# Rebalancing of the one-hot scaling, the store path of the hidden rows, the slow-path multiply counts and the final normalisation loop

A Trainium2 kernel in raw Bass, reviewed for correctness before it was run.

## The reference

~~~python
import numpy as np
import jax
import jax.numpy as jnp
def _softmax(x, axis=-1):
    return jax.nn.softmax(x, axis=axis)
def _gelu(x):
    return jax.nn.gelu(x, approximate=True)
def _silu(x):
    return jax.nn.silu(x)
def _sigmoid(x):
    return jax.nn.sigmoid(x)
def _layernorm(x, axis=-1, eps=1e-05):
    m = jnp.mean(x, axis=axis, keepdims=True)
    v = jnp.var(x, axis=axis, keepdims=True)
    return (x - m) / jnp.sqrt(v + eps)
def _scatter_add(tgt, idx, src, axis=0):
    return tgt.at[idx].add(src)
def _segment_sum(src, seg, n):
    return jax.ops.segment_sum(src, seg, n)
kernel_name = 'mk_gps_d1_gnn_r8_b8b90d'
def setup_inputs(seed: int=0):
    np.random.seed(seed)
    _w = jnp.asarray
    def _rec_inputs():
        import jax
        import jax.numpy as jnp
        _gk = jax.random.key(seed)
        x = -0.0003713 + 1 * jax.random.normal(jax.random.fold_in(_gk, 1), (6250, 256), jnp.float32)
        _s = jax.random.randint(jax.random.fold_in(_gk, 2), (100000,), 0, 6250, jnp.int32)
        _d = jax.random.randint(jax.random.fold_in(_gk, 3), (100000,), 0, 6250, jnp.int32)
        _loop = jnp.arange(6250, dtype=jnp.int32)
        src = jnp.concatenate([_s, _d, _loop])
        dst = jnp.concatenate([_d, _s, _loop])
        _o = jnp.argsort(dst, stable=True)
        src = src[_o]
        dst = dst[_o]
        edge_weight = jax.random.uniform(jax.random.fold_in(_gk, 12), (206250,), jnp.float32, 0.0, 0.999998)
        return (x, src, dst, edge_weight)
    x, src, dst, edge_weight = _rec_inputs()
    def _L0_gnn_setup():
        import jax, jax.numpy as jnp
        import numpy as np
        N_NODES = 6250
        N_EDGES = 37500
        D = 256
        EPS = 1e-12
        def _gcn_layer(x, W, b, src, dst, norm, n_nodes):
            xt = x @ W
            msg = xt[src] * norm[:, None]
            agg = jax.ops.segment_sum(msg, dst, num_segments=n_nodes)
            return jax.nn.relu(agg + b)
        key = jax.random.key(seed)
        ks = jax.random.split(key, 10)
        h5_all = jax.random.normal(ks[0], (N_NODES, D), dtype=jnp.float32)
        edge_index = jax.random.randint(ks[1], (2, N_EDGES), 0, N_NODES, dtype=jnp.int64)
        edge_weight = jax.random.uniform(ks[2], (N_EDGES,), dtype=jnp.float32)
        s = 1.0 / np.sqrt(D)
        W6 = jax.random.normal(ks[3], (D, D), dtype=jnp.float32) * s
        b6 = jnp.zeros((D,), dtype=jnp.float32)
        W7 = jax.random.normal(ks[4], (D, D), dtype=jnp.float32) * s
        b7 = jnp.zeros((D,), dtype=jnp.float32)
        Wp = jax.random.normal(ks[5], (D, D), dtype=jnp.float32) * s
        bp = jnp.zeros((D,), dtype=jnp.float32)
        return {'h5_all': h5_all, 'edge_index': edge_index, 'edge_weight': edge_weight, 'W6': W6, 'b6': b6, 'W7': W7, 'b7': b7, 'Wp': Wp, 'bp': bp}
    _L0_gnn_all = _L0_gnn_setup()
    _L0_gnn_in = {k: v for k, v in _L0_gnn_all.items() if k in ('W6', 'b6', 'W7', 'b7', 'Wp', 'bp')}
    del _L0_gnn_all
    def _L0_mix_setup():
        import jax, jax.numpy as jnp
        import numpy as np
        import math
        EMBED = 256
        HEADS = 4
        HEAD_DIM = EMBED // HEADS
        OUT_DIM = 256
        LN_EPS = 1e-05
        def _qkv_init(key):
            spread = math.sqrt(3.0 / EMBED)
            gain, delta = (0.01, 0.01)
            w = jax.random.uniform(key, (EMBED, EMBED), minval=-spread, maxval=spread) * gain
            return w + delta * jnp.eye(EMBED, dtype=w.dtype)
        def _layer_norm(x, g, b):
            mu = jnp.mean(x, axis=-1, keepdims=True)
            var = jnp.mean(jnp.square(x - mu), axis=-1, keepdims=True)
            return (x - mu) * jax.lax.rsqrt(var + LN_EPS) * g + b
        def _split_heads(x, B, S):
            return x.reshape(B, S, HEADS, HEAD_DIM).transpose(0, 2, 1, 3)
        key = jax.random.key(seed)
        ks = jax.random.split(key, 6)
        seq = jax.random.normal(ks[0], (4, 1024, EMBED), dtype=jnp.float32)
        wq = _qkv_init(ks[1])
        wk = _qkv_init(ks[2])
        wv = _qkv_init(ks[3])
        bound = 1.0 / math.sqrt(EMBED)
        wo = jax.random.uniform(ks[4], (OUT_DIM, EMBED), minval=-bound, maxval=bound)
        bo = jax.random.uniform(ks[5], (OUT_DIM,), minval=-bound, maxval=bound)
        ln_k_g = jnp.ones((HEAD_DIM,), jnp.float32)
        ln_k_b = jnp.zeros((HEAD_DIM,), jnp.float32)
        ln_v_g = jnp.ones((HEAD_DIM,), jnp.float32)
        ln_v_b = jnp.zeros((HEAD_DIM,), jnp.float32)
        return {'seq': seq, 'wq': wq, 'wk': wk, 'wv': wv, 'wo': wo, 'bo': bo, 'ln_k_g': ln_k_g, 'ln_k_b': ln_k_b, 'ln_v_g': ln_v_g, 'ln_v_b': ln_v_b}
    _L0_mix_all = _L0_mix_setup()
    _L0_mix_in = {k: v for k, v in _L0_mix_all.items() if k in ('wq', 'wk', 'wv', 'wo', 'bo', 'ln_k_g', 'ln_k_b', 'ln_v_g', 'ln_v_b')}
    del _L0_mix_all
    def _L0_ffn_setup():
        import math
        import jax, jax.numpy as jnp
        import numpy as np
        CAPACITY_FACTOR = 1.25
        TOP_K = 2
        LN_EPS = 1e-05
        def _layer_norm(x, gamma, beta):
            mu = jnp.mean(x, axis=-1, keepdims=True)
            var = jnp.var(x, axis=-1, keepdims=True)
            return (x - mu) * jax.lax.rsqrt(var + LN_EPS) * gamma + beta
        key = jax.random.key(seed)
        ks = jax.random.split(key, 4)
        B, S, D, F, E = (8, 512, 256, 512, 8)
        x = jax.random.normal(ks[0], (B, S, D), dtype=jnp.float32)
        Wr = jax.random.normal(ks[1], (D, E), dtype=jnp.float32) / np.sqrt(D)
        br = jnp.zeros((E,), jnp.float32)
        W1 = jax.random.normal(ks[2], (E, D, F), dtype=jnp.float32) / np.sqrt(D)
        b1 = jnp.zeros((E, F), jnp.float32)
        W2 = jax.random.normal(ks[3], (E, F, D), dtype=jnp.float32) / np.sqrt(F)
        b2 = jnp.zeros((E, D), jnp.float32)
        gamma = jnp.ones((D,), jnp.float32)
        beta = jnp.zeros((D,), jnp.float32)
        return {'x': x, 'Wr': Wr, 'br': br, 'W1': W1, 'b1': b1, 'W2': W2, 'b2': b2, 'gamma': gamma, 'beta': beta}
    _L0_ffn_all = _L0_ffn_setup()
    _L0_ffn_in = {k: v for k, v in _L0_ffn_all.items() if k in ('Wr', 'br', 'W1', 'b1', 'W2', 'b2', 'gamma', 'beta')}
    del _L0_ffn_all
    return {'x': x, 'src': src, 'dst': dst, 'edge_weight': edge_weight, 'L0_gnn_W6': _L0_gnn_in['W6'], 'L0_gnn_b6': _L0_gnn_in['b6'], 'L0_gnn_W7': _L0_gnn_in['W7'], 'L0_gnn_b7': _L0_gnn_in['b7'], 'L0_gnn_Wp': _L0_gnn_in['Wp'], 'L0_gnn_bp': _L0_gnn_in['bp'], 'L0_mix_wq': _L0_mix_in['wq'], 'L0_mix_wk': _L0_mix_in['wk'], 'L0_mix_wv': _L0_mix_in['wv'], 'L0_mix_wo': _L0_mix_in['wo'], 'L0_mix_bo': _L0_mix_in['bo'], 'L0_mix_ln_k_g': _L0_mix_in['ln_k_g'], 'L0_mix_ln_k_b': _L0_mix_in['ln_k_b'], 'L0_mix_ln_v_g': _L0_mix_in['ln_v_g'], 'L0_mix_ln_v_b': _L0_mix_in['ln_v_b'], 'L0_ffn_Wr': _L0_ffn_in['Wr'], 'L0_ffn_br': _L0_ffn_in['br'], 'L0_ffn_W1': _L0_ffn_in['W1'], 'L0_ffn_b1': _L0_ffn_in['b1'], 'L0_ffn_W2': _L0_ffn_in['W2'], 'L0_ffn_b2': _L0_ffn_in['b2'], 'L0_ffn_gamma': _L0_ffn_in['gamma'], 'L0_ffn_beta': _L0_ffn_in['beta']}
def reference(x, src, dst, edge_weight, L0_gnn_W6, L0_gnn_b6, L0_gnn_W7, L0_gnn_b7, L0_gnn_Wp, L0_gnn_bp, L0_mix_wq, L0_mix_wk, L0_mix_wv, L0_mix_wo, L0_mix_bo, L0_mix_ln_k_g, L0_mix_ln_k_b, L0_mix_ln_v_g, L0_mix_ln_v_b, L0_ffn_Wr, L0_ffn_br, L0_ffn_W1, L0_ffn_b1, L0_ffn_W2, L0_ffn_b2, L0_ffn_gamma, L0_ffn_beta):
    import jax
    import jax.numpy as jnp
    def _L0_gnn_ref(h5_all, edge_index, edge_weight, W6, b6, W7, b7, Wp, bp):
        import jax, jax.numpy as jnp
        import numpy as np
        N_NODES = 6250
        N_EDGES = 37500
        D = 256
        EPS = 1e-12
        def _gcn_layer(x, W, b, src, dst, norm, n_nodes):
            xt = x @ W
            msg = xt[src] * norm[:, None]
            agg = jax.ops.segment_sum(msg, dst, num_segments=n_nodes)
            return jax.nn.relu(agg + b)
        src, dst = (edge_index[0], edge_index[1])
        deg_out = jax.ops.segment_sum(edge_weight, src, num_segments=N_NODES)
        deg_in = jax.ops.segment_sum(edge_weight, dst, num_segments=N_NODES)
        norm = edge_weight * jax.lax.rsqrt(deg_out[src] * deg_in[dst] + EPS)
        h6 = _gcn_layer(h5_all, W6, b6, src, dst, norm, N_NODES)
        h7 = _gcn_layer(h6, W7, b7, src, dst, norm, N_NODES)
        out = h7 @ Wp + bp
        return out
    def _L0_mix_ref(seq, wq, wk, wv, wo, bo, ln_k_g, ln_k_b, ln_v_g, ln_v_b):
        import jax, jax.numpy as jnp
        import numpy as np
        import math
        EMBED = 256
        HEADS = 4
        HEAD_DIM = EMBED // HEADS
        OUT_DIM = 256
        LN_EPS = 1e-05
        def _qkv_init(key):
            spread = math.sqrt(3.0 / EMBED)
            gain, delta = (0.01, 0.01)
            w = jax.random.uniform(key, (EMBED, EMBED), minval=-spread, maxval=spread) * gain
            return w + delta * jnp.eye(EMBED, dtype=w.dtype)
        def _layer_norm(x, g, b):
            mu = jnp.mean(x, axis=-1, keepdims=True)
            var = jnp.mean(jnp.square(x - mu), axis=-1, keepdims=True)
            return (x - mu) * jax.lax.rsqrt(var + LN_EPS) * g + b
        def _split_heads(x, B, S):
            return x.reshape(B, S, HEADS, HEAD_DIM).transpose(0, 2, 1, 3)
        B, S, _ = seq.shape
        q = _split_heads(seq @ wq.T, B, S)
        k = _split_heads(seq @ wk.T, B, S)
        v = _split_heads(seq @ wv.T, B, S)
        k = _layer_norm(k, ln_k_g, ln_k_b)
        v = _layer_norm(v, ln_v_g, ln_v_b)
        kv = jnp.einsum('bhsd,bhse->bhde', k, v) / S
        ga = jnp.einsum('bhsd,bhde->bhse', q, kv)
        ga = ga.transpose(0, 2, 1, 3).reshape(B, S, EMBED)
        return ga @ wo.T + bo
    def _L0_ffn_ref(x, Wr, br, W1, b1, W2, b2, gamma, beta):
        import math
        import jax, jax.numpy as jnp
        import numpy as np
        CAPACITY_FACTOR = 1.25
        TOP_K = 2
        LN_EPS = 1e-05
        def _layer_norm(x, gamma, beta):
            mu = jnp.mean(x, axis=-1, keepdims=True)
            var = jnp.var(x, axis=-1, keepdims=True)
            return (x - mu) * jax.lax.rsqrt(var + LN_EPS) * gamma + beta
        B, S, D = x.shape
        E = Wr.shape[1]
        N = B * S
        K = TOP_K
        logits = jnp.mean(x, axis=1) @ Wr + br
        routing_weights = jax.nn.softmax(logits, axis=-1)
        capacity = float(math.ceil(N * CAPACITY_FACTOR / E))
        expected_loads = routing_weights.sum(axis=0) * (N / B)
        scale = jnp.where(expected_loads > capacity, capacity / expected_loads, 1.0)
        routing_weights = jax.nn.softmax(routing_weights * scale, axis=-1)
        rw_tok = jnp.broadcast_to(routing_weights[:, None, :], (B, S, E)).reshape(N, E)
        top_w, top_i = jax.lax.top_k(rw_tok, K)
        top_w = jax.nn.softmax(top_w, axis=-1)
        xf = x.reshape(N, D)
        h = jax.nn.gelu(jnp.einsum('nd,edf->enf', xf, W1) + b1[:, None, :], approximate=False)
        y = jnp.einsum('enf,efd->end', h, W2) + b2[:, None, :]
        w_dense = jnp.zeros((N, E), x.dtype).at[jnp.arange(N)[:, None], top_i].add(top_w)
        out = jnp.einsum('ne,end->nd', w_dense, y).reshape(B, S, D)
        out = _layer_norm(out + x, gamma, beta)
        return out
    edge_index = jnp.stack([src, dst])
    xn = _layernorm(x, axis=-1)
    x = x + _L0_gnn_ref(xn, edge_index, edge_weight, L0_gnn_W6, L0_gnn_b6, L0_gnn_W7, L0_gnn_b7, L0_gnn_Wp, L0_gnn_bp) + _L0_mix_ref(xn[None], L0_mix_wq, L0_mix_wk, L0_mix_wv, L0_mix_wo, L0_mix_bo, L0_mix_ln_k_g, L0_mix_ln_k_b, L0_mix_ln_v_g, L0_mix_ln_v_b)[0]
    x = x + _L0_ffn_ref(_layernorm(x, axis=-1)[None], L0_ffn_Wr, L0_ffn_br, L0_ffn_W1, L0_ffn_b1, L0_ffn_W2, L0_ffn_b2, L0_ffn_gamma, L0_ffn_beta)[0]
    return x
_drawn_inputs = setup_inputs
def setup_inputs(seed=0):
    import zlib
    import numpy as np
    out = dict(_drawn_inputs(seed))
    spreads = {'L0_gnn_b6': (0.0, 0.609),
     'L0_gnn_b7': (0.0, 0.324),
     'L0_gnn_bp': (0.0, 0.1),
     'L0_mix_ln_k_g': (1.0, 0.6),
     'L0_mix_ln_k_b': (0.0, 0.8),
     'L0_mix_ln_v_g': (1.0, 0.6),
     'L0_mix_ln_v_b': (0.0, 0.8),
     'L0_ffn_br': (0.0, 0.1),
     'L0_ffn_b1': (0.0, 0.371),
     'L0_ffn_b2': (0.0, 0.505),
     'L0_ffn_gamma': (1.0, 0.2),
     'L0_ffn_beta': (0.0, 0.314)}
    factors = {'edge_weight': 23.547,
     'L0_gnn_W6': 8.212,
     'L0_mix_wq': 8.0,
     'L0_mix_wk': 8.0,
     'L0_mix_wv': 8.0,
     'L0_mix_wo': 8.0,
     'L0_mix_bo': 4.349,
     'L0_ffn_Wr': 8.0}
    for name, (base, spread) in spreads.items():
        noise = np.random.default_rng([zlib.crc32(name.encode()), seed]).standard_normal(out[name].shape)
        drawn = base * np.exp(spread * noise) if base else spread * noise
        out[name] = jnp.asarray(drawn.astype(out[name].dtype))
    for name, factor in factors.items():
        out[name] = (out[name] * factor).astype(out[name].dtype)
    return out
~~~

## The kernel before

This version passed the check below.

Parts that the change does not touch are left out, as marked.

~~~python
import concourse.bass as bass
from concourse import mybir
from contextlib import ExitStack
N = 6250
D = 256
E = 206250
NE = 8
F = 512
CAPACITY = 977.0
P = 128
W = 32
QT = 4
R = 125
NT = N // R
HI = -(-N // P)
AW = max(HI * P, N + W)
TR = -(-E // P)
ND = 18
KT = 30
GR = 6
GT = GR * QT
NG = -(-(TR - KT * ND) // GT)
NQ = NG * GR
NR = NG * QT
T = KT * ND + QT * NQ
TS = QT * NQ
TD = KT * ND
PD = 14
RT = 7
HR = NT * RT
ZB = 96
SL = 64
CR = 1000
SP_ = 2 * SL + P
RQ = 6
TW = 258
SH = 20
INV = -(-(1 << SH) // R)
assert all(n * INV >> SH == n // R for n in range(N))
CHUNKS = [(c, min(4, NT - c)) for c in range(0, NT, 4)]
NC = len(CHUNKS)
LNB = 5
NB = NT // LNB
RD = 5
DB = 8
NA = 5
GW = 16
RG = -(-T // GW)
RB = 2
CW = 4 * D
RF = 3
FIRST = 6
MLS = 3
SD = 8
PA = 10
TB = 7
TK = 12
HK = R + 2 * NT
XC = D + 1
AP_ = NT * P
PW = AP_ // PA
BATCHES = [(t, min(DB, T - t)) for t in range(0, T, DB)]
BUILD_AT = {}
for _d in range(ND):
    for _t in range(KT):
        BUILD_AT.setdefault(_d * PD + _t * PD // KT, []).append(_d * KT + _t)
MULT_AT = {}
# ... lines 68 to 70 left out
FIN_AT = {(d + 2) * PD: d for d in range(ND)}
JD = [((d + 2) * PD - 3) // GR for d in range(ND)]
assert JD[-1] <= NG and max(len(b) for b in BUILD_AT.values()) <= MLS
ORDER = []
# ... lines 75 to 78 left out
FIRST_TILE = {}
# ... lines 80 to 87 left out
COLUMNS = [FIRST_TILE["r", QT * g + j] + r for g in range(NG) for r in range(GR) for j in range(QT)]
COLUMNS += [FIRST_TILE["c", d] + k for d in range(ND) for k in range(KT)]
PARTS = [("r", j) for j in range(NR)] + [("c", d) for d in range(ND)]
LO_MIN = {u: int(FIRST_TILE[u] * P * N / E) - SL for u in PARTS}
LO_MAX = {u: LO_MIN[u] + 2 * SL for u in PARTS}
ORIGIN = {u: max(LO_MIN[u], 0) // CR * CR for u in PARTS}
ADD_AT = {(g + 1) * GR + 1: g for g in range(NG)}
LAST = max(max(ADD_AT), max(FIN_AT))
ADDED = []
# ... lines 97 to 101 left out
ADD_NO = {u: k for k, (_, u) in enumerate(ADDED)}
ADD_STEP = {u: s for s, u in ADDED}
NU = len(ADDED)
# ... lines 105 to 118 left out
HID_AT = hidden_steps()
STEPS0 = max(max(HID_AT) + 2, LAST + 1)
KV_STEPS = NT * 5
LATE_AT = FIRST + KV_STEPS + 2
assert LATE_AT > ND * PD
X_AT = {max(at for at, m in MULT_AT.items() if (ND - 1, 10 * p + 9) in m) + 1: p for p in (0, 1, 3)}
# ... lines 125 to 147 left out
STREAM_AT = stream_steps()
# ... lines 149 to 158 left out
ALU = mybir.AluOpType
ACT = mybir.ActivationFunctionType
AX = mybir.AxisListType
N_NEED = 3 * (NR + ND) + 16
# ... lines 163 to 167 left out
def gnn_block(nc, srcT, srcR, dstT, dstR, dstO, wO, wT, x, W6, b6, W7, b7, Wp, bp, wkvT, woT, wq, bo, lng, lnb,
              Wr, br, W1, b1, W2, b2, gamma, beta, need, out):
    ctx = ExitStack()
    with ctx:
        def sb(name, shape, dt=fp32):
            return ctx.enter_context(nc.sbuf_tensor(name, shape, dt))
        def dram(name, shape, dt=fp32):
            return nc.dram_tensor(name, shape, dt, kind="Internal").ap()
        def sem(name):
            return ctx.enter_context(nc.semaphore(name))
# ... lines 178 to 197 left out
        X = xb[:, :].rearrange("p (t c) -> p t c", c=XC)
        ab = sb("ab", [P, 2 * AP_ + 8])
        A = [ab[0:R, k * AP_:(k + 1) * AP_].rearrange("p (h c) -> p h c", c=P) for k in range(2)]
# ... lines 201 to 232 left out
        LNG, LNB_ = lnp[:, 0:2 * D], lnp[:, 2 * D:4 * D]
# ... lines 234 to 272 left out
        HOT = RD * DB * HK
# ... lines 274 to 279 left out
        U = NR + ND
# ... lines 281 to 287 left out
        TQ_ = U + 2 * NR + 2 * TD
# ... lines 289 to 301 left out
        XN = ring(ab, AP_ + RB * CW, RB)
# ... lines 303 to 307 left out
        XT = mlb[:, 0:16 * R].rearrange("p (k h n) -> p k h n", k=2, h=2)
# ... lines 309 to 311 left out
        XF = [xb[:, 8 * F + k * 8 * R:8 * F + (k + 1) * 8 * R].rearrange("p (h n) -> p h n", h=2) for k in range(RF)]
        FN = ring(xb, 8 * F + RF * 8 * R, RF)
# ... lines 314 to 317 left out
        PS = [ctx.enter_context(nc.psum_tensor(f"ps{i}", [P, 512], fp32)) for i in range(8)]
        psb = [PS[k][0:R, 0:HR].rearrange("p (h r) -> p h r", r=RT) for k in (2, 7)]
        def rows_of(ap, c):
            return ap[CHUNKS[c][0] * R:(CHUNKS[c][0] + CHUNKS[c][1]) * R, :].rearrange("(t p) d -> p t d", p=R)
        def tile_rows(ap, i):
            return ap[i * R:(i + 1) * R, 0:D]
        def blocks(ap):
            return ap[:, 0:D].rearrange("(b t p) d -> b p t d", t=LNB, p=R)
        s_const = sem("s_const")
        l_src, l_w, l_dR, l_ins, l_nb, l_wts = (sem("l_" + k) for k in ("src", "w", "dR", "ins", "nb", "wts"))
        N_WTS = 8
# ... lines 329 to 336 left out
        s_eq, s_S, s_mm, s_cp, s_tr, s_add, s_dad, s_pass = (
            sem(k) for k in ("s_eq", "s_S", "s_mm", "s_cp", "s_tr", "s_add", "s_dad", "s_pass"))
        s_xs, s_M, s_L, s_az, s_bld, s_ev, s_c0, s_r0, s_mul, s_lc, s_tc = (
            sem(k) for k in ("s_xs", "s_M", "s_L", "s_az", "s_bld", "s_ev", "s_c0", "s_r0", "s_mul", "s_lc", "s_tc"))
        l_as = [sem("l_as0"), sem("l_as1")]
        l_kx = [sem("l_kx0"), sem("l_kx1")]
        s_ktr, s_kxc, s_kmm, s_kv, s_ksq, s_kk = (sem(k) for k in ("s_ktr", "s_kxc", "s_kmm", "s_kv", "s_ksq", "s_kk"))
        s_mrg, s_hmm, s_hsq, s_hri, s_hadd, s_hrl, s_hz = (
            sem(k) for k in ("s_mrg", "s_hmm", "s_hsq", "s_hri", "s_hadd", "s_hrl", "s_hz"))
        l_t2 = [sem("l_t2_0"), sem("l_t2_1")]
        l_xr, l_w2, l_rdi, l_rb = (sem(k) for k in ("l_xr", "l_w2", "l_rdi", "l_rb"))
        l_ap = [sem(f"l_ap{k}") for k in range(5)]
        s_bd, s_mp, s_ma = sem("s_bd"), sem("s_mp"), sem("s_ma")
        l_xs = [sem("l_xs0"), sem("l_xs1")]
        l_cy, l_cx, l_cn, l_ct, l_cz = ([sem(f"{k}{j}") for j in range(2)] for k in ("l_cy", "l_cx", "l_cn", "l_ct", "l_cz"))
        c_scl, c_bo = sem("c_scl"), sem("c_bo")
        c_hid, c_relu, c_out, c_add, c_ag, c_sq, c_xn, c_tr, c_cp = (
            [sem(f"{k}{j}") for j in range(2)] for k in ("c_hid", "c_relu", "c_out", "c_add", "c_ag", "c_sq", "c_xn", "c_tr",
                                                         "c_cp"))
        c_st, c_inv = sem("c_st"), sem("c_inv")
        s_r, s_log, s_sh, s_exp, s_b2 = (sem(k) for k in ("s_r", "s_log", "s_sh", "s_exp", "s_b2"))
        PICK, GAP, PAIR = 3, 4, 5
        l_up, l_dn = [sem("l_up0"), sem("l_up1")], sem("l_dn")
        f_up, f_act, f_dn, f_v, f_add, f_var, f_pow, f_o = (
            sem(k) for k in ("f_up", "f_act", "f_dn", "f_v", "f_add", "f_var", "f_pow", "f_o"))
        l_xf = [sem(f"l_xf{k}") for k in range(RF)]
        l_f = [sem(f"l_f{k}") for k in range(RF)]
        l_o = [sem(f"l_o{k}") for k in range(RF)]
        w_S, w_ps, w_v, w_m, w_sq, w_rel, w_row, w_rf = (
            sem(k) for k in ("w_S", "w_ps", "w_v", "w_m", "w_sq", "w_rel", "w_row", "w_rf"))
        def loads_of(n, parity):
            return (n + 1 - parity) // 2
        def kv_copied(s):
            return min(max((s - FIRST) // 5 + 1, 0), NT)
        def hidden_issued(s):
            return sum(1 for at in HID_AT if at + 1 <= s)
        def builds_before(s):
            return sum(len(b) for at, b in BUILD_AT.items() if at < s)
        def batches_before(s):
            return sum(1 for at in BUILD_AT if at < s)
        def base_col(rows):
            return rows % CR
        def half(c):
            return (1, 0) if c == NC - 1 else (0, c)
        def order_of(c, seg):
            kind = [c_ for s in sorted(STREAM_AT) for c_, k in STREAM_AT[s] if k == seg]
            return kind.index(c) + 1
        def stats_until(c):
            kind = [c_ for s in sorted(STREAM_AT) for c_, k in STREAM_AT[s] if k == "stat"]
            return sum(CHUNKS[c_][1] for c_ in kind[:kind.index(c) + 1])
        def slot_of(t):
            s = next(at for at, b in BUILD_AT.items() if t in b)
# ... lines 389 to 411 left out
        def pe_program(e):
            e.wait_ge(s_const, 8)
            for c, (t0, n) in enumerate(BATCHES):
                r = c % RD
                e.wait_ge(s_hl, c + 1)
                e.wait_ge(s_wa, NA * c + min(NA, n))
                if n > NA:
                    e.wait_ge(s_wp, c + 1)
# ... lines 420 to 508 left out
            def dense(L, d, k):
# ... lines 510 to 525 left out
                if k % 10 == 9:
                    ins.then_inc(s_mul, 1)
            def dense_turn(L, d):
                e.wait_ge(s_lc, L * ND + d + 1)
# ... lines 530 to 634 left out
                        e.wait_ge(l_cz[k], 16 * loads_of(c + 1, k))
                    for t in range(2):
                        o = (t0 + t) * R
                        for h in range(2):
                            e.matmul(B_out[0:R, t * D:(t + 1) * D], XTc[k][:, h, o:o + R], msb[:, h, :],
                                     start=h == 0, stop=False)
                        for h in range(2):
                            ins = e.matmul(B_out[0:R, t * D:(t + 1) * D], h7[:, k, h, o:o + R], wp[:, h, :],
                                           start=False, stop=h == 1)
                    ins.then_inc(c_out[j], 1)
                if seg in ("tr0", "tr1"):
                    h = int(seg[-1])
                    e.wait_ge(c_xn[j], 4 * ci + n)
                    if 2 * ci + h >= 1:
                        e.wait_ge(c_cp[j], 2 * ci + h)
                    for t in range(n):
                        ins = e.transpose(B_tr[:, t * R:(t + 1) * R], XN[k][0:R, t, h * P:(h + 1) * P], ident[0:R, 0:R])
                    ins.then_inc(c_tr[j], 1)
            with e.If(flag != 0):
                slow_sums(1)
                e.wait_ge(s_pass, 2)
                e.sem_inc(s_mul, 5 * ND)
                for s in range(STEPS1):
                    for d, k in MULT_AT.get(s, ()):
                        if k % 10 == 0:
                            e.wait_ge(l_ap[k // 10], 32 * (d + 1))
                    for c, seg in STREAM_AT.get(s, ()):
                        stream(c, seg, True)
            with e.Else():
                for s in range(STEPS1):
                    sums(1, s)
                    for c, seg in STREAM_AT.get(s, ()):
                        if c == NC - 1 and seg == "hid0":
                            e.wait_ge(s_add, 2 * NU)
                        stream(c, seg, False)
            e.wait_ge(s_pass, 2)
            e.wait_ge(s_r, 1)
            for h in range(2):
                ins = e.matmul(PS[0][0:1, 0:NE], csum[:, h:h + 1], wr[:, h, :], start=h == 0, stop=h == 1)
            ins.then_inc(s_log, 1)
            e.wait_ge(s_sh, PAIR)
            e.matmul(PS[6][:, 0:2], ones[0:1, :], rt[0:1, 11, 0:2], start=True, stop=True).then_inc(s_log, 1)
            def up(c):
                wd = CHUNKS[c][1] * R
                e.wait_ge(l_xf[c % RF], 16 * (c // RF + 1))
                for m in range(8):
                    k, j, u = m // 4, m % 4, c * 8 + m
                    if c == 0 and j == 0:
                        e.wait_ge(l_up[k], 16 * 2)
                    if u >= 4:
                        e.wait_ge(f_act, u - 3)
                    for h in range(2):
                        ins = e.matmul(PS[j][:, 0:wd], M1[:, k, h, j * P:(j + 1) * P], XF[c % RF][:, h, 0:wd],
                                       start=h == 0, stop=h == 1)
                    ins.then_inc(f_up, 1)
            def down(c):
                (i0, n), rr, k = CHUNKS[c], c % 2, c % 2
                e.wait_ge(f_act, 8 * (c + 1))
                if c >= 2:
                    e.wait_ge(f_add, 2 * (c - 1))
                for t0 in range(0, n, 2):
                    pb = PS[4 + 2 * k + t0 // 2]
                    for t in range(2):
                        for m in range(8):
                            ins = e.matmul(pb[0:R, t * D:(t + 1) * D], hT[:, rr, m, (t0 + t) * R:(t0 + t + 1) * R],
                                           M2[:, m // 4, m % 4, :], start=m == 0, stop=m == 7)
                    ins.then_inc(f_dn, 1)
            up(0)
            e.wait_ge(s_b2, 4)
# ... lines 704 to 711 left out
        def dve_program(e):
# ... lines 713 to 766 left out
            def tile_bounds(n):
# ... lines 768 to 782 left out
                if n == 11:
                    e.wait_ge(s_qb, 5)
                    e.wait_ge(l_ins, 16 * 2)
                    e.tensor_tensor(rel4, dT4, qlo3.unsqueeze(2).to_broadcast([P, NG, GR, QT]), ALU.subtract).then_inc(s_qb, 1)
                if n == 12:
                    e.tensor_tensor(rel[:, TS:T], dT[:, TS:T], mind, ALU.subtract).then_inc(s_qb, 1)
# ... lines 789 to 808 left out
                if n == 18:
                    e.wait_ge(s_qb, 14)
                    e.tensor_copy(tbt.rearrange("p (d k) -> p d k", k=TK)[:, :, 0:KT // 3], pk).then_inc(s_qb, 1)
                    e.tensor_copy(tbc, tc).then_inc(s_qb, 1)
            def worst(k, ap):
                e.tensor_reduce(sv[0:1, k:k + 1], ap, AX.X, ALU.max).then_inc(s_st, 1)
            def checks(n):
                if n == 20:
# ... lines 817 to 865 left out
            for c, (t0, n) in enumerate(BATCHES):
# ... lines 867 to 869 left out
                e.tensor_tensor(hot_hi[:, r, 0:n, :], iof[:, 0:NT].unsqueeze(1).to_broadcast([P, n, NT]),
                                hi_f[:, t0:t0 + n].unsqueeze(2).to_broadcast([P, n, NT]), ALU.is_equal).then_inc(s_hh, 1)
                e.tensor_tensor(hot_lo[:, r, 0:n, :], iof[:, 0:R].unsqueeze(1).to_broadcast([P, n, R]),
                                lo_f[:, t0:t0 + n].unsqueeze(2).to_broadcast([P, n, R]), ALU.is_equal).then_inc(s_hl, 1)
                norm_x(c - 10)
                tile_bounds(c - 14)
# ... lines 876 to 954 left out
            def hidden(i, slowly):
                k = i % 2
                e.wait_ge(s_hmm, i + 1)
                if i >= 2:
                    e.wait_ge(l_t2[k], 16 * loads_of(i - 1, k))
                if slowly:
                    e.tensor_tensor(hid[0:R, k, :], PS[4][0:R, D:2 * D], B6[0:R, :], ALU.add).then_inc(s_hadd, 1)
                    return
                e.wait_ge(s_hsq, i + 1)
# ... lines 964 to 1039 left out
            def hots(s):
# ... lines 1041 to 1046 left out
                e.tensor_tensor(Mb[:, o:o + n, :], iof[:, 0:HR].unsqueeze(1).to_broadcast([P, n, HR]),
                                rel[:, c0:c0 + n].unsqueeze(2).to_broadcast([P, n, HR]), ALU.is_equal).then_inc(s_M, 1)
                for k in range(n):
                    e.tensor_scalar(Lb[:, o + k, :], iof[:, 0:R], srcf[:, c0 + k:c0 + k + 1], wn[:, c0 + k:c0 + k + 1],
                                    ALU.is_equal, ALU.mult).then_inc(s_L, 1)
            def clear(d):
                if d >= 2:
                    e.wait_ge(s_mul, 5 * (d - 1))
                    e.wait_ge(l_as[d % 2], 16 * PA * loads_of(d - 1, d % 2))
                e.memset(A[d % 2][:, :, ZB:P], 0.0).then_inc(s_az, 1)
            def first_column(t):
# ... lines 1058 to 1065 left out
                o = A[d % 2][:, :, bass.ds(tile_columns.of(t), 1)]
                e.tensor_tensor(o, o, side[0:R, n % SD, :].unsqueeze(2), ALU.add).then_inc(s_r0, 1)
            def settle(ins):
                ins.then_inc(w_v, 1)
# ... lines 1070 to 1172 left out
            e.wait_ge(s_kk, NT)
            e.wait_ge(s_mul, 5 * ND)
            e.wait_ge(l_as[1], 16 * PA * loads_of(ND, 1))
            e.memset(bdt[:, :, :], 0.0).then_inc(s_bd, 1)
# ... lines 1177 to 1184 left out
            def stream(c, seg, slowly):
# ... lines 1186 to 1192 left out
                if seg == "scl" and not slowly:
# ... lines 1194 to 1204 left out
                    o = acc[:, :, c0:c0 + wd]
                    e.tensor_tensor(o, o, rdb[:, 0:wd].unsqueeze(1).to_broadcast([P, 2, wd]), ALU.mult).then_inc(c_scl, 1)
                if seg == "relu0":
                    e.wait_ge(l_cy[k], 16 * loads_of(c + 1, k))
                    z = X2[k][0:R, 0:n, :]
                    e.tensor_tensor(z, z, BOP[0:R, :].unsqueeze(1).to_broadcast([R, n, D]), ALU.add).then_inc(c_bo, 1)
                if seg == "relu1" and not slowly:
                    e.wait_ge(c_hid[j], 2 * ci + 2)
# ... lines 1213 to 1264 left out
            def link(ins):
                done[0] += 1
                ins.then_inc(s_r, 1)
                e.wait_ge(s_r, done[0])
            def row(k):
                return rt[0:1, k, :]
            def one(k, c=0):
                return rt[0:1, k, c:c + 1]
            for j in range(2):
                e.wait_ge(c_cp[j], 2 * (1 if j else NC - 1))
            link(e.tensor_reduce(csum, cs[:, :, :], AX.X, ALU.add))
            e.wait_ge(s_log, 1)
            link(e.tensor_scalar(row(1), PS[0][0:1, 0:NE], 1.0 / N, None, ALU.mult))
            link(e.tensor_tensor(row(1), row(1), row(0), ALU.add))
            def softmax(n, a_, o):
                link(e.tensor_reduce(one(15), row(a_), AX.X, ALU.max))
                e.tensor_scalar(row(o), row(a_), one(15), None, ALU.subtract).then_inc(s_sh, 1)
                e.wait_ge(s_exp, n + 1)
                link(e.tensor_reduce(one(15), row(o), AX.X, ALU.add))
# ... lines 1284 to 1286 left out
            link(e.tensor_scalar(row(3), row(2), float(N), None, ALU.mult))
            link(e.reciprocal(row(3), row(3)))
            link(e.tensor_scalar(row(3), row(3), CAPACITY, 1.0, ALU.mult, ALU.min))
            link(e.tensor_tensor(row(3), row(2), row(3), ALU.mult))
            softmax(1, 3, 4)
            link(e.tensor_copy(row(5), row(4)))
            for k in range(2):
                link(e.tensor_reduce(one(6, k), row(5), AX.X, ALU.max))
                link(e.tensor_scalar(row(7), row(5), one(6, k), None, ALU.is_equal))
                link(e.tensor_scalar(row(7), row(7), -100.0, 100.0, ALU.mult, ALU.add))
                link(e.tensor_tensor(row(7), row(7), iof[0:1, 0:NE], ALU.add))
                link(e.tensor_reduce(one(8, k), row(7), AX.X, ALU.min))
                link(e.tensor_scalar(row(9), iof[0:1, 0:NE], one(8, k), -100.0, ALU.is_equal, ALU.mult))
                link(e.tensor_tensor(row(5), row(5), row(9), ALU.add))
            e.tensor_copy(rti, rt[0:1, 8, 0:2]).then_inc(s_sh, 1)
            e.tensor_tensor(one(10), one(6, 1), one(6, 0), ALU.subtract).then_inc(s_sh, 1)
            e.wait_ge(s_exp, 3)
            link(e.tensor_scalar(one(10), one(11, 1), 1.0, None, ALU.add))
            link(e.reciprocal(one(11, 0), one(10)))
            e.tensor_tensor(one(11, 1), one(11, 1), one(11, 0), ALU.mult).then_inc(s_sh, 1)
            e.wait_ge(s_log, 2)
            link(e.tensor_copy(wbc[:, :], PS[6][:, 0:2]))
            e.wait_ge(l_dn, 16 * 6)
            for k in range(2):
                e.tensor_scalar(b2r[0:1, k, :], b2r[0:1, k, :], one(11, k), None, ALU.mult).then_inc(s_b2, 1)
            for k in range(2):
                e.tensor_scalar(M2[:, k, :, :], M2[:, k, :, :], wbc[:, k:k + 1], None, ALU.mult).then_inc(s_b2, 1)
            e.wait_ge(s_log, 3)
            e.tensor_copy(b2bc, PS[7][:, 0:D]).then_inc(s_b2, 1)
            e.wait_ge(s_b2, 5)
            steps = [0]
            def flow(ins):
                steps[0] += 1
                ins.then_inc(f_v, 1)
            def settled():
                e.wait_ge(f_v, steps[0])
            for c in range(NC):
                (i0, n), k = CHUNKS[c], c % 2
                fn, f2_ = FN[c % RF], F2[c % RF]
                e.wait_ge(l_f[c % RF], 32 * (c // RF + 1))
                for t0 in range(0, n, 2):
                    pb = PS[4 + 2 * k + t0 // 2]
                    u = 2 * c + t0 // 2 + 1
                    e.wait_ge(f_dn, u)
                    z = fn[0:R, t0:t0 + 2, :]
                    e.tensor_tensor(z, z, pb[0:R, 0:2 * D].rearrange("p (t d) -> p t d", d=D), ALU.add).then_inc(f_add, 1)
                e.wait_ge(f_add, u)
                Z, O = fn[0:R, 0:n, :], f2_[0:R, 0:n, :]
                flow(e.tensor_tensor(Z, Z, b2bc[0:R, :].unsqueeze(1).to_broadcast([R, n, D]), ALU.add))
                settled()
                for t in range(n):
                    flow(e.bn_stats(st[0:R, k, t, :], fn[0:R, t, :]))
                settled()
                for t in range(n):
                    flow(e.bn_aggr(mv[0:R, k, t, :], st[0:R, k, t, :]))
                settled()
                e.tensor_scalar(mv[0:R, k, 0:n, 1], mv[0:R, k, 0:n, 1], 1e-5, None, ALU.add).then_inc(f_var, 1)
                e.wait_ge(f_pow, c + 1)
                for t in range(n):
                    flow(e.tensor_scalar(fn[0:R, t, :], fn[0:R, t, :], mv[0:R, k, t, 0:1], rs[0:R, k, t:t + 1],
                                         ALU.subtract, ALU.mult))
                settled()
                flow(e.tensor_tensor(Z, Z, GAM[0:R, :].unsqueeze(1).to_broadcast([R, n, D]), ALU.mult))
                settled()
                flow(e.tensor_tensor(Z, Z, BET[0:R, :].unsqueeze(1).to_broadcast([R, n, D]), ALU.add))
                settled()
                e.tensor_tensor(O, O, Z, ALU.add).then_inc(f_o, 1)
                e.wait_ge(f_o, c + 1)
        def act_program(e):
            e.wait_ge(l_w, 16)
            e.wait_ge(s_const, 8)
            def norm_x(n):
                b, ph = divmod(n, 9)
                k = b % 2
                if n < 0 or b >= NB:
                    return
                if ph == 1:
                    e.wait_ge(s_nv, 13 * b + 10)
                    e.activation(rs[0:R, k, :], mv[0:R, k, :, 1], ACT.Sqrt, bias=eps5[0:R, :]).then_inc(s_nsq, 1)
                for t in {6: (0, 1), 7: (2, 3), 8: (4,)}.get(ph, ()):
                    if t == 0:
                        e.wait_ge(s_nv, 13 * b + 13)
                    row = X[0:R, LNB * b + t, 0:D]
                    e.activation(row, row, ACT.Identity, bias=mv[0:R, k, t, 0:1], scale=rs[0:R, k, t:t + 1]).then_inc(s_nx, 1)
            for c, (t0, n) in enumerate(BATCHES):
                r = c % RD
                e.wait_ge(s_hh, c + 1)
                for j in range(min(NA, n)):
                    e.activation(hot_w[:, r, j, :], hot_hi[:, r, j, :], ACT.Copy,
                                 scale=wn[:, t0 + j:t0 + j + 1]).then_inc(s_wa, 1)
# ... lines 1377 to 1391 left out
                        e.wait_ge(l_xs[k], 16 * loads_of(i - 1, k))
                    e.activation(xT[:, k, :, :], PS[4][:, 0:2 * P].rearrange("p (h c) -> p h c", h=2)[:, :, 0:R],
                                 ACT.Copy).then_inc(s_kxc, 1)
                if ph == 2:
                    e.wait_ge(s_kv, 8 * i + 3)
                    e.activation(sq[0:R, :], kvs[0:R, :], ACT.Square).then_inc(s_ksq, 1)
                if ph == 3:
                    e.wait_ge(s_kv, 8 * i + 4)
                    e.activation(h8[0:R, 2, :], h8[0:R, 1, :], ACT.Sqrt, bias=eps5[0:R, :], scale=1.0 / 64).then_inc(s_ksq, 1)
            def degree_root(i):
                e.wait_ge(s_hmm, i + 1)
                if i >= 2:
                    e.wait_ge(s_hri, i - 1)
                e.activation(dsq[0:R, i % 2:i % 2 + 1], PS[4][0:R, P - 2:P - 1], ACT.Sqrt, bias=eps30[0:R, :]).then_inc(s_hsq, 1)
            def hidden(i, slowly):
                row = hid[0:R, i % 2, :]
                e.wait_ge(s_hadd, i + 1)
                if slowly:
                    e.activation(row, row, ACT.Relu).then_inc(s_hrl, 1)
                else:
                    e.activation(row, row, ACT.Relu, scale=scl[0:R, i, 1:2]).then_inc(s_hrl, 1)
            def lift(L, g):
                wd = XC if L == 0 else D
                e.wait_ge(s_mm, L * NQ + GR * (g + 1))
                if L * NG + g >= 1:
                    e.wait_ge(s_tr, L * NG + g)
                e.activation(ag[:, 0:wd], PS[g % 2][:, 0:wd], ACT.Copy).then_inc(s_cp, 1)
            def lift_chunk(L, d):
                wd = XC if L == 0 else D
                e.wait_ge(s_mul, 5 * (L * ND + d + 1))
                if L * ND + d >= 1:
                    e.wait_ge(s_tc, L * ND + d)
                e.activation(agd[:, 0:wd], PS[3][:, 0:wd], ACT.Copy).then_inc(s_lc, 1)
            tile_columns = TileColumns(e, "at")
            def evict(t):
                d, k = divmod(t, KT)
                b = tile_columns.of(t)
                e.wait_ge(s_bld, t + 1)
                if t >= 1:
                    e.wait_ge(s_ev, t)
                if k == 0:
                    e.wait_ge(s_az, d + 1)
                    e.activation(A[d % 2][:, :, bass.ds(b, RT)], psb[t % 2], ACT.Copy).then_inc(s_ev, 1)
# ... lines 1435 to 1437 left out
                if n >= SD:
                    e.wait_ge(s_r0, n - SD + 1)
                e.activation(side[0:R, n % SD, :].unsqueeze(2), psb[t % 2][:, :, 0:1], ACT.Copy).then_inc(s_c0, 1)
            def scale_rows(s):
                for t in range(4 * s, min(4 * s + 4, NT)):
# ... lines 1443 to 1446 left out
            def slow_rows(L):
                table, wd = (t2, D) if L else (t1, TW)
                at = [e.alloc_register(f"row{L}_{j}") for j in range(16)]
                with e.Fori(0, TD) as t:
# ... lines 1451 to 1522 left out
            with e.If(flag != 0):
                for k in range(2):
                    e.wait_ge(l_t2[k], 16 * loads_of(NT, k))
                slow_rows(1)
                for s in range(STEPS1):
# ... lines 1528 to 1543 left out
            for k in range(2):
                e.wait_ge(l_up[k], 16 * 2)
                e.wait_ge(l_cx[k], 16 * loads_of(NC, k))
            for c in range(NC):
                (i0, n), rr = CHUNKS[c], c % 2
                wd = n * R
                if c >= 2:
                    e.wait_ge(f_dn, 2 * (c - 1))
                for m in range(8):
                    k, j = m // 4, m % 4
                    e.wait_ge(f_up, 8 * c + m + 1)
                    e.activation(hT[:, rr, m, 0:wd], PS[j][:, 0:wd], ACT.Gelu, bias=b1c[:, k, j:j + 1]).then_inc(f_act, 1)
        def pool_program(e):
            e.iota(iof[:, :], [[1, max(HR, P)]], base=0, channel_multiplier=0,
# ... lines 1558 to 1599 left out
            for L in range(2):
                if L == 1:
                    for k in range(2):
                        e.wait_ge(l_t2[k], 16 * loads_of(NT, k))
                table, width = (t2, D) if L else (t1, TW)
                for j in range(NQ):
# ... lines 1606 to 1616 left out
            for c in range(NC):
                n, k = CHUNKS[c][1], c % 2
                e.wait_ge(f_var, c + 1)
                e.tensor_tensor(rs[0:R, k, 0:n], mv[0:R, k, 0:n, 1], nhalf[0:R, :].to_broadcast([R, n]),
                                ALU.pow).then_inc(f_pow, 1)
        def sp_program(e):
            e.dma_start(src[:, :], srcT).then_inc(l_src, 16)
# ... lines 1624 to 1643 left out
            e.dma_start(mins, minsd.rearrange("g c -> (g c)").partition_broadcast(P)).then_inc(l_bnd, 16)
            e.dma_start(maxs, maxsd.rearrange("g c -> (g c)").unsqueeze(0)).then_inc(l_bnd, 16)
            for b in range(NB):
                e.wait_ge(s_nx, LNB * (b + 1))
# ... lines 1648 to 1653 left out
            def kv_load(i):
# ... lines 1655 to 1658 left out
                if i >= 2:
                    e.wait_ge(s_ktr, i - 1)
                e.dma_start(xt[0:R, k, :], tile_rows(t1, i)).then_inc(l_kx[k], 16)
            def store_A(d, p):
                if p == 0:
# ... lines 1664 to 1677 left out
            def reload_X(p):
                e.wait_ge(s_mul, 5 * (ND - 1) + p + 1)
                for k in range(2):
                    e.wait_ge(l_t2[k], 16 * loads_of((21, 42, NT, 40, NT)[p], k))
                e.dma_start(X[0:R, NT // 5 * p:NT // 5 * (p + 1), 0:D],
                            t2[N // 5 * p:N // 5 * (p + 1), :].rearrange("(t p) d -> p t d", p=R)).then_inc(l_xr, 16)
            FIRST_A = {ND * PD + 2 * p + 1: p for p in range(5)}
            kv_load(0)
            kv_load(1)
            for s in range(STEPS0):
                if s % PD < PA and 1 <= s // PD <= ND:
                    store_A(s // PD - 1, s % PD)
                i, ph = divmod(s - FIRST, 5)
                if ph == 1 and 0 <= i < NT - 2:
                    kv_load(i + 2)
                if ph == 1 and 0 <= i < NT:
                    e.wait_ge(s_kxc, i + 1)
                    e.dma_start(xtd[i // 4].rearrange("p (h n) -> p h n", h=2)[:, :, i % 4 * R:(i % 4 + 1) * R],
                                xT[:, i % 2, :, :]).then_inc(l_xs[i % 2], 16)
                if s in X_AT:
                    reload_X(X_AT[s])
                if s in FIRST_A:
                    if FIRST_A[s] == 0:
                        e.wait_ge(s_mul, 5 * (ND - 1))
                        e.wait_ge(l_as[0], 16 * PA * loads_of(ND, 0))
                    load_A(0, FIRST_A[s])
                if s - 1 in HID_AT:
                    i = HID_AT[s - 1]
                    e.wait_ge(s_hrl, i + 1)
                    e.dma_start(tile_rows(t2, i), hid[0:R, i % 2, :]).then_inc(l_t2[i % 2], 16)
                if s == LATE_AT:
                    load_late_weights()
            e.dma_start(rsd_in.rearrange("(t p) -> p t", p=R), rdi[0:R, :], allow_slow_non_contiguous=True).then_inc(l_rdi, 16)
            for k in range(2):
                e.wait_ge(l_xs[k], 16 * loads_of(NT, k))
                e.wait_ge(l_t2[k], 16 * loads_of(NT, k))
            for p in (2, 4):
                reload_X(p)
            e.wait_ge(l_rdi, 16)
            def root_load(c):
                i0, n = CHUNKS[c]
                e.dma_start(rdb[:, 0:n * R], rsd_in[i0 * R:(i0 + n) * R].partition_broadcast(P)).then_inc(l_rb, 16)
            root_load(0)
            def stream(c, seg):
                (i0, n), k = CHUNKS[c], c % 2
                j, ci = half(c)
                if seg == "scl":
                    if c == 0:
                        e.wait_ge(s_ma, 4)
                    if c >= RB:
                        e.wait_ge(c_out[0], 2 * (c - RB + 1))
# ... lines 1729 to 1732 left out
                if seg == "hid0":
                    if c + 1 < NC:
                        e.wait_ge(c_scl, c + 1)
                        root_load(c + 1)
# ... lines 1737 to 1750 left out
            def fetch_up(c):
                k = c % RF
                if c >= RF:
                    e.wait_ge(f_up, 8 * (c - RF + 1))
                e.dma_start(XF[k], x2t[c].rearrange("p (h n) -> p h n", h=2)).then_inc(l_xf[k], 16)
            for s in range(STEPS1):
                if s == max(FIN_AT) + 1:
                    e.wait_ge(s_mul, 10 * ND)
                    for k in range(2):
                        e.wait_ge(l_ct[k], 16 * loads_of(RF, k))
                    for c in range(RF):
                        fetch_up(c)
                for d, p in refill.get(s, ()):
                    e.wait_ge(s_mul, 5 * (ND + d) + p + 1)
                    load_A(d + 1, p)
                for c, seg in STREAM_AT.get(s, ()):
# ... lines 1767 to 1775 left out
            e.dma_start(GAM, gamma.rearrange("a d -> (a d)").partition_broadcast(P)).then_inc(l_dn, 16)
            e.dma_start(BET, beta.rearrange("a d -> (a d)").partition_broadcast(P)).then_inc(l_dn, 16)
            for k in range(2):
                e.wait_ge(l_cx[k], 16 * loads_of(NC, k))
                e.wait_ge(l_cn[k], 16 * loads_of(NC, k))
                e.wait_ge(l_ct[k], 16 * loads_of(NC, k))
            def fetch(c):
                n, k = CHUNKS[c][1], c % RF
                if c >= RF:
                    e.wait_ge(l_o[k], 16 * (c // RF))
                e.dma_start(FN[k][0:R, 0:n, :], rows_of(x2nd, c)).then_inc(l_f[k], 16)
                e.dma_start(F2[k][0:R, 0:n, :], rows_of(x2d, c)).then_inc(l_f[k], 16)
            for k in range(2):
                e.dma_start(M2[:, k, :, :], W2[bass.ds(pick[k], 1), :, :].rearrange(
# ... lines 1790 to 1793 left out
            for c in range(NC):
                if c + 3 < NC:
                    fetch_up(c + 3)
                if c + 2 < NC:
                    fetch(c + 2)
                e.wait_ge(f_o, c + 1)
                e.dma_start(rows_of(out, c), F2[c % RF][0:R, 0:CHUNKS[c][1], :]).then_inc(l_o[c % RF], 16)
            for k in range(RF):
                e.wait_ge(l_o[k], 16 * len(range(k, NC, RF)))
        block = ctx.enter_context(nc.Block())
        @block.tensor
# ... lines 1805 to 1818 left out
def kernel(**inputs):
# ... lines 1820 to 1857 left out
    for name, v in args_.items():
        v = np.ascontiguousarray(v)
        arrays[f"in_{name}"] = v
        aps[name] = nc.dram_tensor(f"in_{name}", v.shape, mybir.dt.from_np(v.dtype), kind="ExternalInput").ap()
    o = nc.dram_tensor("out_x", (N, D), fp32, kind="ExternalOutput").ap()
# ... lines 1863 to 1866 left out
~~~

## The change

The change takes work and waits off the busy queues. ScalarE takes six of the eight weighted one-hot tiles of a batch instead of five, and it issues the store of each hidden row tile itself, directly after its Relu, so the sync queue no longer waits for each tile. In the last phase the bias and beta additions move off the critical chain: `early(c + 1)` adds `b2bc` and `BET` to the next chunk's loaded tiles, ordered by a new semaphore `f_pre`. On the slow path TensorE raises `s_mul` one step at a time, so the refills of A follow its progress as they do on the fast path.

~~~diff
--- before.py
+++ after.py
@@ -42,9 +42,9 @@
 LNB = 5
 NB = NT // LNB
 RD = 5
 DB = 8
-NA = 5
+NA = 6
 GW = 16
 RG = -(-T // GW)
 RB = 2
 CW = 4 * D
@@ -356,10 +356,10 @@
         c_st, c_inv = sem("c_st"), sem("c_inv")
         s_r, s_log, s_sh, s_exp, s_b2 = (sem(k) for k in ("s_r", "s_log", "s_sh", "s_exp", "s_b2"))
         PICK, GAP, PAIR = 3, 4, 5
         l_up, l_dn = [sem("l_up0"), sem("l_up1")], sem("l_dn")
-        f_up, f_act, f_dn, f_v, f_add, f_var, f_pow, f_o = (
-            sem(k) for k in ("f_up", "f_act", "f_dn", "f_v", "f_add", "f_var", "f_pow", "f_o"))
+        f_up, f_act, f_dn, f_v, f_pre, f_add, f_var, f_pow, f_o = (
+            sem(k) for k in ("f_up", "f_act", "f_dn", "f_v", "f_pre", "f_add", "f_var", "f_pow", "f_o"))
         l_xf = [sem(f"l_xf{k}") for k in range(RF)]
         l_f = [sem(f"l_f{k}") for k in range(RF)]
         l_o = [sem(f"l_o{k}") for k in range(RF)]
         w_S, w_ps, w_v, w_m, w_sq, w_rel, w_row, w_rf = (
@@ -652,13 +652,14 @@
                     ins.then_inc(c_tr[j], 1)
             with e.If(flag != 0):
                 slow_sums(1)
                 e.wait_ge(s_pass, 2)
-                e.sem_inc(s_mul, 5 * ND)
                 for s in range(STEPS1):
                     for d, k in MULT_AT.get(s, ()):
                         if k % 10 == 0:
                             e.wait_ge(l_ap[k // 10], 32 * (d + 1))
+                        if k % 10 == 9:
+                            e.sem_inc(s_mul, 1)
                     for c, seg in STREAM_AT.get(s, ()):
                         stream(c, seg, True)
             with e.Else():
                 for s in range(STEPS1):
@@ -1319,22 +1320,27 @@
                 steps[0] += 1
                 ins.then_inc(f_v, 1)
             def settled():
                 e.wait_ge(f_v, steps[0])
+            def early(c):
+                n = CHUNKS[c][1]
+                e.wait_ge(l_f[c % RF], 32 * (c // RF + 1))
+                for ap, add in ((FN, b2bc), (F2, BET)):
+                    z = ap[c % RF][0:R, 0:n, :]
+                    e.tensor_tensor(z, z, add[0:R, :].unsqueeze(1).to_broadcast([R, n, D]), ALU.add).then_inc(f_pre, 1)
+            early(0)
             for c in range(NC):
                 (i0, n), k = CHUNKS[c], c % 2
                 fn, f2_ = FN[c % RF], F2[c % RF]
-                e.wait_ge(l_f[c % RF], 32 * (c // RF + 1))
+                e.wait_ge(f_pre, 2 * (c + 1))
                 for t0 in range(0, n, 2):
                     pb = PS[4 + 2 * k + t0 // 2]
                     u = 2 * c + t0 // 2 + 1
                     e.wait_ge(f_dn, u)
                     z = fn[0:R, t0:t0 + 2, :]
                     e.tensor_tensor(z, z, pb[0:R, 0:2 * D].rearrange("p (t d) -> p t d", d=D), ALU.add).then_inc(f_add, 1)
                 e.wait_ge(f_add, u)
                 Z, O = fn[0:R, 0:n, :], f2_[0:R, 0:n, :]
-                flow(e.tensor_tensor(Z, Z, b2bc[0:R, :].unsqueeze(1).to_broadcast([R, n, D]), ALU.add))
-                settled()
                 for t in range(n):
                     flow(e.bn_stats(st[0:R, k, t, :], fn[0:R, t, :]))
                 settled()
                 for t in range(n):
@@ -1347,12 +1353,11 @@
                                          ALU.subtract, ALU.mult))
                 settled()
                 flow(e.tensor_tensor(Z, Z, GAM[0:R, :].unsqueeze(1).to_broadcast([R, n, D]), ALU.mult))
                 settled()
-                flow(e.tensor_tensor(Z, Z, BET[0:R, :].unsqueeze(1).to_broadcast([R, n, D]), ALU.add))
-                settled()
                 e.tensor_tensor(O, O, Z, ALU.add).then_inc(f_o, 1)
-                e.wait_ge(f_o, c + 1)
+                if c + 1 < NC:
+                    early(c + 1)
         def act_program(e):
             e.wait_ge(l_w, 16)
             e.wait_ge(s_const, 8)
             def norm_x(n):
@@ -1409,8 +1414,10 @@
                 if slowly:
                     e.activation(row, row, ACT.Relu).then_inc(s_hrl, 1)
                 else:
                     e.activation(row, row, ACT.Relu, scale=scl[0:R, i, 1:2]).then_inc(s_hrl, 1)
+                e.wait_ge(s_hrl, i + 1)
+                e.dma_start(tile_rows(t2, i), row).then_inc(l_t2[i % 2], 16)
             def lift(L, g):
                 wd = XC if L == 0 else D
                 e.wait_ge(s_mm, L * NQ + GR * (g + 1))
                 if L * NG + g >= 1:
@@ -1700,12 +1707,8 @@
                     if FIRST_A[s] == 0:
                         e.wait_ge(s_mul, 5 * (ND - 1))
                         e.wait_ge(l_as[0], 16 * PA * loads_of(ND, 0))
                     load_A(0, FIRST_A[s])
-                if s - 1 in HID_AT:
-                    i = HID_AT[s - 1]
-                    e.wait_ge(s_hrl, i + 1)
-                    e.dma_start(tile_rows(t2, i), hid[0:R, i % 2, :]).then_inc(l_t2[i % 2], 16)
                 if s == LATE_AT:
                     load_late_weights()
             e.dma_start(rsd_in.rearrange("(t p) -> p t", p=R), rdi[0:R, :], allow_slow_non_contiguous=True).then_inc(l_rdi, 16)
             for k in range(2):
~~~

## The check

The check is the build for the chip, then a run in the instruction-level simulator with its race detector on. The run must end, and the outputs must be finite and agree with the reference within bounds. The ways it can end:

A. it passes
B. a data race: two accesses to the same memory (SBUF, PSUM or DRAM) that nothing orders, a PSUM bank conflict among them
C. a semaphore race: a wait that different increments can meet, or an increment or clear that is not ordered with a wait and can change what the wait sees
D. deadlock or hang: instructions wait on each other for ever, whether the build finds the cycle, the simulator stops, or the run times out
E. NaN or inf turns up in an output or on the way
F. wrong values: finite, but they differ from the reference by more than the check allows
G. a read of memory that was never written or still holds another tile's data, or an access out of bounds
H. the build refuses the kernel: no space, an operand or instruction that the hardware rules do not allow, or a check of the builder such as low-precision accumulation
I. the chip stops the program with an error

## The review, before the run

**Sync queue after the removed store (least trust).** The deleted block held `e.wait_ge(s_hrl, i + 1)` as well as the DMA. `STEPS0` is at least `max(HID_AT) + 2`, so SP used to leave the loop having seen `s_hrl` at 50.

The next SP instruction is `e.dma_start(rsd_in..., rdi[0:R, :], ...).then_inc(l_rdi, 16)`, with no wait of its own. `rdi` appears to hold the inverse roots of the in-degrees, one column per tile. ScalarE's `degree_root(i)` writes `dsq` from `PS[4]`, and VectorE's reciprocal in `hidden(i)` counts `s_hri`. That part of `hidden` is not shown, but `rdb`, loaded from `rsd_in`, scales layer 1, and the degree exists only once tile i is summed.

The old order was: reciprocal, then `s_hadd`, then Relu with `s_hrl`, then SP. After the change nothing in the shown loop replaces it. The waits `e.wait_ge(l_t2[k], 16 * loads_of(NT, k))` stand after the `rdi` DMA.

What SP still knows at that point:
- `reload_X` runs in the loop for p = 0, 1, 3 and waits for at most 42 stores, so columns 0 to 41 are covered.
- Its largest `s_mul` wait is 5·17 + 4 = 89, reached before `FIN_AT` of the last chunk at step 19·14 = 266.
- The last `store_A` step is 261, the last `FIRST_A` step is 261, and `LATE_AT` is 258. The bodies of `store_A`, `load_A` and the late weights are hidden, but at those steps they cannot wait for tile 49.

The last row group is added at 45·6 + 1 = 271, so hidden tile 49 comes later still. SP can send the DMA while the last columns are still to be written. VectorE then writes `rdi` with no order against the DMA's read. The late columns may also be NaN in `rsd_in`, but they reach arithmetic only at the `scl` multiply, well after the conflicting write.

**Hidden store on ScalarE.** `e.wait_ge(s_hrl, i + 1)` orders the Relu before the DMA. VectorE's `l_t2[k] >= 16 * loads_of(i - 1, k)` covers exactly the earlier stores of that parity. One store per parity is in flight, so no wait can be met by a mixture. The readers of `t2` still wait on `l_t2`. SP's waits for 21, 40 and 42 stores do not hold back ScalarE, so no cycle appears.

**NA = 6.** T = 540 + 1080 = 1620, which gives 202 batches of 8 and one of 4. ScalarE adds 6 per full batch and 4 in the last; TensorE waits for `NA * c + min(NA, n)`, which is 1216 at the end. The wait on `s_wp` is skipped only for the short last batch, as before. The hidden Pool code must use the same symbol; the old value worked the same way. `hot_w` keeps its shape.

**Final loop.** `early(c)` waits for both loads through `l_f`, and `f_pre >= 2 * (c + 1)` covers both writes before either tile is read. `b2bc` is ready through `s_b2 >= 5`; `BET` relies on `l_dn >= 96`, as before. SP refills a slot only after `l_o`, which follows `f_o`, so dropping VectorE's own wait on `f_o` does not expose a slot. Fetch c + 1 is issued before SP waits for chunk c, so there is no cycle. `st`, `mv` and `rs` are separated by the remaining `settled()` calls and `f_var`/`f_pow`. The `f_v` target is counted from the calls, so removing two per chunk is consistent.

**Numerics.** Adding b2 before the PSUM sum, and beta to the residual, only reorders fp32 additions.

**Slow path.** Five increments per chunk, at k = 9, 19, 29, 39, 49, total 5·ND, as the single increment did. Load (d, p) needs the count from (d − 1, p), which comes earlier. The ordinary inputs probably do not enter this branch.

**Build.** One more semaphore; a rough count of the visible ones stays under the 256 on the core, of which some are reserved. No new operand form appears.

Chances: A 9%, B 74%, C 3%, D 2%, E 4%, F 2%, G 5%, H 1%, I 0%.

Forecast: B

## The result

The version read memory that it had not written, or went out of bounds.

~~~text
RuntimeError: Attempt to read data for sbuf tensor rdi (id: 30) accessed memory that's partially uninitialized
~~~

## The repair

A later version passed the same check. Against the failing version:

~~~diff
--- before.py
+++ after.py
@@ -1704,24 +1704,24 @@
                 if s in X_AT:
                     reload_X(X_AT[s])
                 if s in FIRST_A:
                     if FIRST_A[s] == 0:
                         e.wait_ge(s_mul, 5 * (ND - 1))
                         e.wait_ge(l_as[0], 16 * PA * loads_of(ND, 0))
                     load_A(0, FIRST_A[s])
                 if s == LATE_AT:
                     load_late_weights()
-            e.dma_start(rsd_in.rearrange("(t p) -> p t", p=R), rdi[0:R, :], allow_slow_non_contiguous=True).then_inc(l_rdi, 16)
             for k in range(2):
                 e.wait_ge(l_xs[k], 16 * loads_of(NT, k))
                 e.wait_ge(l_t2[k], 16 * loads_of(NT, k))
             for p in (2, 4):
                 reload_X(p)
+            e.dma_start(rsd_in.rearrange("(t p) -> p t", p=R), rdi[0:R, :], allow_slow_non_contiguous=True).then_inc(l_rdi, 16)
             e.wait_ge(l_rdi, 16)
             def root_load(c):
                 i0, n = CHUNKS[c]
                 e.dma_start(rdb[:, 0:n * R], rsd_in[i0 * R:(i0 + n) * R].partition_broadcast(P)).then_inc(l_rb, 16)
             root_load(0)
             def stream(c, seg):
                 (i0, n), k = CHUNKS[c], c % 2
                 j, ci = half(c)
                 if seg == "scl":
~~~

## Which parts matter

Each of these was run through the same check:

- only the part of the repair at lines 1713 to 1713 (from `e.dma_start(rsd_in.rearrange("(t p) -> p t", p=R), rdi[0:R, :], allow_`) of the failing version: deadlocked ("DeadlockException: Deadlock detected! / simulate(): machine quiescent with 22 timeline(s) still parked — deadlock: /   core 0 I-11172: parked on DeviceAcquire { device: Engine { engine: PE, component: WAIT_STAGE }, role: OTHER, parts: DeviceParts { mask: 65535, mode: 0 } }")
- only the part of the repair at lines 1719 to 1719 (from `e.wait_ge(l_rdi, 16)`) of the failing version: read memory that it had not written, or went out of bounds, as before

## Why

The fault is a wait that went away together with the instruction it stood beside. In the earlier version SP's step loop held `e.wait_ge(s_hrl, i + 1)` in front of each hidden-row store. `STEPS0` is at least `max(HID_AT) + 2`, so the loop always reached the last of the 50 tiles. SP therefore left the loop with `s_hrl` at 50.

The next SP instruction, `e.dma_start(rsd_in.rearrange("(t p) -> p t", p=R), rdi[0:R, :], ...)`, has no wait of its own. It relied on that count.

The change moves the stores to ScalarE and deletes both SP lines. In the printed code, what SP then still knows about hidden tiles comes from `reload_X`. Inside the loop it runs for p = 0, 1 and 3, and its store counts there are 21, 42 and 40. So SP can reach the `rdi` DMA without the last of the 50 tiles known to be done.

The DMA reads all NT columns of `rdi`. Columns of tiles not yet finished have never been written, and the simulator refuses the read: "accessed memory that's partially uninitialized". The word "partially" fits a buffer filled tile by tile.

The repair is one move. It deletes the DMA at its old place and issues it after the loop that contains `e.wait_ge(l_t2[k], 16 * loads_of(NT, k))`, and after `reload_X(2)` and `reload_X(4)`. `loads_of(50, k)` is 25 for each parity, so both semaphores must reach 400 and all 50 stores must have landed.

Each store is issued by ScalarE after `e.wait_ge(s_hrl, i + 1)`, behind the Relu, which waits for VectorE's `s_hadd`. This is the same chain that ordered `rdi` before, one link longer. The repair therefore restores the order; it does not only quiet the checker.

No cycle arises, because those stores belong to the hidden rows and need nothing from `rsd_in`. The `l_xs` wait in the same loop covers other stores. The place after the two reloads looks like more than is needed; issuing the DMA directly behind the `l_t2` waits was not run. Neither was keeping it in place behind `e.wait_ge(s_hrl, NT)`.

The runs of parts agree:
- Adding only the second DMA before `e.wait_ge(l_rdi, 16)` leaves the early one, and the same failure remains.
- Deleting only the early DMA removes the uninitialised read but deadlocks. In SP's order the deleted DMA came first, as the only increment of `l_rdi` in the printed code, then `e.wait_ge(l_rdi, 16)`, then `root_load(0)`. With no increment SP stops at the wait and loads no `rdb`, so the layer-1 scaling and everything behind it have nothing to go on.

That message names one parked PE instruction, I-11172, and counts 22 parked timelines. It does not show which line that instruction is.

`NA = 6`, `f_pre` with `early`, the slow-path `s_mul` increments and the stores on ScalarE are kept unchanged in the version that passed, so none of them is itself a fault under this check; whether the check's inputs entered the slow path is not shown. Moving the stores only made SP's lines look removable.

The evidence does not settle which columns were missing. The line that writes `rdi` is left out above, so the claim that it precedes `s_hadd` or `s_hrl` rests on the earlier version and the repair both passing.

## On a chip

It could do harm: the DMA would copy whatever SBUF holds in the late columns of `rdi` into `rsd_in`, and the layer-1 scaling of those nodes would use it without any error being raised. The Trainium skill, "DMA: Bandwidth & Descriptors", says that DMA engines do not wait on semaphores and that any wait happens on the issuing sequencer, and here the sequencer has none in the printed code that covers the last tiles. Whether SP really runs ahead of the last tiles on hardware was not run.

## The review in hindsight

The review found the cause exactly. It named the deleted `s_hrl` wait, the bare `rdi` DMA behind it, and the 42 stores that SP still waited for. It chose B at 74% and gave G only 5%.

The step that went wrong is "The late columns may also be NaN in `rsd_in`, but they reach arithmetic only at the `scl` multiply, well after the conflicting write." It assumed that a DMA may carry unwritten bytes along and that the first complaint would come from the later write. This was not checked against the order of events the review had itself worked out: the read comes first.

The code points to G. The DMA reads the whole of `rdi`, one column per tile, and on the review's own account a tile's degree exists only once that tile is summed. An early read then meets unwritten bytes, not old values, unless a line left out above fills `rdi` first. A checker of unwritten memory can object at the read itself, before a second access exists for a race to be reported.

Nothing in the runs contradicts the other sections: the stores on ScalarE, `NA`, the final loop and the slow-path counts all stay in the version that passed, though whether the slow path was entered is not shown.

## What to carry to other kernels

When a DMA moves to another engine's queue, the wait that stood before it on the old queue may go too. List every later instruction on the old queue, first those that carry no wait of their own but also those that wait on something else, and ask which remaining count still covers the memory it touches. When the unordered source is filled only once, the early read can meet unwritten memory; here that error was reported and no race was. When such a DMA is moved, keep its completion increment ahead of the wait on it: deleting the early copy alone deadlocked here.
